# A change to a kernel

A Trainium2 kernel in raw Bass. Each change is traced through the code before it is run; then its result is given, and at the end why.

## The inputs

From the reference program:

~~~python
kernel_name = 'mk_xattn_seq_d1_seqx_r4_ac4c1b'
_drawn_inputs = setup_inputs
def setup_inputs(seed: int=0):
    np.random.seed(seed)
    _w = jnp.asarray
    def _rec_inputs():
        import jax
        import jax.numpy as jnp
        _rk = jax.random.key(seed)
        x = -0.0002928 + 1 * jax.random.normal(jax.random.fold_in(_rk, 1), (8, 256, 256), jnp.float32)
        _lenS = 256 - jax.random.randint(jax.random.fold_in(_rk, 7), (8,), 0, max(1, 256 // 4) + 1, jnp.int32)
        _lenS2 = 256 - jax.random.randint(jax.random.fold_in(_rk, 8), (8,), 0, max(1, 256 // 4) + 1, jnp.int32)
        _ctx_768P = jax.random.normal(jax.random.fold_in(_rk, 11), (8, 16, 192), jnp.float32)
        _ctx_768c = jax.random.dirichlet(jax.random.fold_in(_rk, 511), 0.3 * jnp.ones((16,), jnp.float32), (8, 256))
        _ctx_768t = jnp.einsum('bsk,bkd->bsd', _ctx_768c, _ctx_768P)
        _ctx_768t = _ctx_768t * jax.lax.rsqrt(jnp.mean(jnp.square(_ctx_768t)) + 1e-12) * 0.953939
        ctx_768 = 2.09791e-05 + 1.00001 * (_ctx_768t + 0.3 * jax.random.normal(jax.random.fold_in(_rk, 611), (8, 256, 192), jnp.float32))
        return (x, ctx_768)
    x, ctx_768 = _rec_inputs()
    def _L0_xattn_setup():
        import jax, jax.numpy as jnp
        import numpy as np
        D_Q, D_CTX, N_HEADS, HEAD_DIM = (256, 192, 16, 64)
        INNER = N_HEADS * HEAD_DIM
        EPS = 1e-05
        def _layernorm(x, gamma, beta):
            mu = jnp.mean(x, axis=-1, keepdims=True)
            var = jnp.var(x, axis=-1, keepdims=True)
            return (x - mu) * jax.lax.rsqrt(var + EPS) * gamma + beta
        key = jax.random.key(seed)
        ks = jax.random.split(key, 8)
        B, NQ, NC = (4, 256, 256)
        s_q = 1.0 / np.sqrt(D_Q)
        s_c = 1.0 / np.sqrt(D_CTX)
        s_i = 1.0 / np.sqrt(INNER)
        return {'x': jax.random.normal(ks[0], (B, NQ, D_Q), jnp.float32), 'context': jax.random.normal(ks[1], (B, NC, D_CTX), jnp.float32), 'Wq': jax.random.normal(ks[2], (D_Q, INNER), jnp.float32) * s_q, 'Wk': jax.random.normal(ks[3], (D_CTX, INNER), jnp.float32) * s_c, 'Wv': jax.random.normal(ks[4], (D_CTX, INNER), jnp.float32) * s_c, 'Wo': jax.random.normal(ks[5], (INNER, D_Q), jnp.float32) * s_i, 'bo': jnp.zeros((D_Q,), jnp.float32), 'gamma': jnp.ones((D_Q,), jnp.float32), 'beta': jnp.zeros((D_Q,), jnp.float32)}
    _L0_xattn_all = _L0_xattn_setup()
    _L0_xattn_in = {k: v for k, v in _L0_xattn_all.items() if k in ('Wq', 'Wk', 'Wv', 'Wo', 'bo', 'gamma', 'beta')}
    del _L0_xattn_all
    return {'x': x, 'ctx_768': ctx_768, 'L0_xattn_Wq': _L0_xattn_in['Wq'], 'L0_xattn_Wk': _L0_xattn_in['Wk'], 'L0_xattn_Wv': _L0_xattn_in['Wv'], 'L0_xattn_Wo': _L0_xattn_in['Wo'], 'L0_xattn_bo': _L0_xattn_in['bo'], 'L0_xattn_gamma': _L0_xattn_in['gamma'], 'L0_xattn_beta': _L0_xattn_in['beta']}
def setup_inputs(seed=0):
    import zlib
    import numpy as np
    out = dict(_drawn_inputs(seed))
    spreads = {'L0_xattn_bo': (0.0, 0.1), 'L0_xattn_gamma': (1.0, 0.2), 'L0_xattn_beta': (0.0, 0.309)}
    factors = {}
    for name, (base, spread) in spreads.items():
        noise = np.random.default_rng([zlib.crc32(name.encode()), seed]).standard_normal(out[name].shape)
        drawn = base * np.exp(spread * noise) if base else spread * noise
        out[name] = jnp.asarray(drawn.astype(out[name].dtype))
    for name, factor in factors.items():
        out[name] = (out[name] * factor).astype(out[name].dtype)
    return out
~~~

## The kernel

This version passes the check below. Parts that the changes do not touch are left out, as marked.

~~~python
import concourse.bass as bass
from concourse import mybir
from contextlib import ExitStack
def cross_attention_block(nc, x, ctx_in, w_q, w_k, w_v, w_o, b_o, gamma, beta, out):
    fp32 = mybir.dt.float32
    fp32r = mybir.dt.float32r
    ALU = mybir.AluOpType
    ACT = mybir.ActivationFunctionType
    AX = mybir.AxisListType.X
    P = 128
    SEQS, ROWS, D = x.shape
    D_CTX = ctx_in.shape[2]
    INNER = w_q.shape[1]
    HEAD = 64
    HALF = P // 2
    PAIRS = INNER // P
    RT = ROWS // P
    DT = D // P
    EPS = 1e-5
    SCALE = HEAD ** -0.5
    GROUP = 4
    BATCH = 2
    HEADS = 2 * BATCH
    PER_SEQ = PAIRS // BATCH
    STEPS = SEQS * PER_SEQ
    LOOP_FROM, LOOP_STEPS, LOOPS = 2, 2 * PER_SEQ, 3
    LAST = STEPS + 2
    CT = 3
    CREST = D_CTX - P
    x_v = x.rearrange("b (r p) d -> b p r d", p=P)
    c_v = ctx_in.rearrange("b (r p) d -> b p r d", p=P)
# ... lines 32 to 52 stand in the diff
            return ctx.enter_context(nc.sbuf_tensor(name, shape, dt))
        def bank(name):
            return ctx.enter_context(nc.psum_tensor(name, [P, 512], fp32))
        def sem(name):
            return ctx.enter_context(nc.semaphore(name))
        w_raw = sb("w_raw", [P, TILES, INNER])
        w_hi = sb("w_hi", [P, TILES, INNER], fp32r)
        w_lo = sb("w_lo", [P, TILES, INNER], fp32r)
        ident = sb("ident", [P, P])
        gamma_c = sb("gamma_c", [P, DT])
        beta_c = sb("beta_c", [P, DT])
        bo_b = sb("bo_b", [P, D])
        neg_half = sb("neg_half", [P, RT])
        x_in = sb("x_in", [P, 2, RT, D])
        c_in = sb("c_in", [P, 2, RT, D_CTX])
        bn = sb("bn", [P, RT, 6])
        mean_var = sb("mean_var", [P, RT, 2])
        var_eps = sb("var_eps", [P, RT])
        rstd = sb("rstd", [P, RT])
        x_norm = sb("x_norm", [P, RT, D])
        x_bias = sb("x_bias", [P, 2, RT, D])
        h_full = sb("h_full", [P, DT, ROWS])
        h_hi = sb("h_hi", [P, 2, DT, ROWS], fp32r)
        h_lo = sb("h_lo", [P, 2, DT, ROWS], fp32r)
        c_t = sb("c_t", [P, 2, CT, ROWS], fp32r)
        qk_hi = sb("qk_hi", [P, BATCH, 2, ROWS], fp32r)
        qk_lo = sb("qk_lo", [P, BATCH, 2, ROWS], fp32r)
        v_sb = sb("v_sb", [P, 2, RT, GROUP * P])
        neg_max = sb("neg_max", [P, HEADS, RT])
        sums = sb("sums", [P, HEADS, RT])
        inv = sb("inv", [P, HEADS, RT])
        prob = sb("prob", [P, HEADS, RT, ROWS])
        prob_t = sb("prob_t", [P, HEADS, RT, ROWS])
        mix_hi = sb("mix_hi", [P, BATCH, ROWS], fp32r)
        mix_lo = sb("mix_lo", [P, BATCH, ROWS], fp32r)
        y_sb = sb("y_sb", [P, 2, RT, D])
        st_ps = [bank(f"st{e}_ps") for e in range(HEADS)]
        mix_ps = bank("mix_ps")
        o_ps = bank("o_ps")
        w0_ps = bank("w0_ps")
        w1_ps = bank("w1_ps")
        w_in = [sem(f"w_in{i}") for i in range(len(PIECES))]
        x_loaded = [sem("x_loaded0"), sem("x_loaded1")]
        c_loaded = [sem("c_loaded0"), sem("c_loaded1")]
        small_in = sem("small_in")
        bo_in = sem("bo_in")
        ident_zero = sem("ident_zero")
        consts_ready = sem("consts_ready")
        w_hi_ready = sem("w_hi_ready")
        w_lo_ready = sem("w_lo_ready")
        w_lo_pool_ready = sem("w_lo_pool_ready")
        stats_done = sem("stats_done")
        aggr_done = sem("aggr_done")
        var_ready = sem("var_ready")
        rstd_ready = sem("rstd_ready")
        x_norm_ready = sem("x_norm_ready")
        x_bias_ready = sem("x_bias_ready")
# ... lines 110 to 115 stand in the diff
        c_lo_ready = sem("c_lo_ready")
        projected = sem("projected")
        qk_hi_ready = sem("qk_hi_ready")
        qk_lo_ready = sem("qk_lo_ready")
        v_made = sem("v_made")
        v_ready = sem("v_ready")
        scores_made = sem("scores_made")
        max_ready = sem("max_ready")
        prob_ready = sem("prob_ready")
        inv_ready = sem("inv_ready")
        scaled = sem("scaled")
        turned = sem("turned")
        prob_t_ready = [sem("prob_t_ready_even"), sem("prob_t_ready_odd")]
        mixed = sem("mixed")
        mix_hi_ready = sem("mix_hi_ready")
        mix_lo_ready = sem("mix_lo_ready")
        o_added = sem("o_added")
        y_ready = sem("y_ready")
        y_free = [sem("y_free0"), sem("y_free1")]
        block = ctx.enter_context(nc.Block())
        def of_seq(u, offset, first=0):
            b, rest = divmod(u - offset, PER_SEQ)
            return b if rest == 0 and first <= b < SEQS else None
        def walk(engine, step):
            for u in range(-1, LOOP_FROM):
                step(u, lambda n: 0)
            with engine.Fori(0, LOOPS) as turn:
                for u in range(LOOP_FROM, LOOP_FROM + LOOP_STEPS):
                    step(u, lambda n: turn * n)
            for u in range(LOOP_FROM + LOOP_STEPS * LOOPS, LAST):
                step(u, lambda n: 0)
        def weights_ready(engine, n):
            engine.wait_ge(w_hi_ready, n)
            lo = sum(1 for piece in LO_VECTOR if piece < n)
            if lo:
                engine.wait_ge(w_lo_ready, lo)
# ... lines 152 to 158 stand in the diff
                return n if isinstance(n, int) else sp.snap(n)
            def load_weight(n):
                i, c0, c1 = PIECES[n]
                dst = w_raw[:, i, c0:c1]
                if i in (Q0, Q0 + 1):
                    sp.dma_start(dst, w_q[(i - Q0) * P:(i - Q0 + 1) * P, c0:c1])\
                        .then_inc(w_in[n], 16)
                elif i < O0:
                    w = w_k if i < Q0 else w_v
                    if i in (K0, V0):
                        sp.dma_start(dst, w[0:P, c0:c1]).then_inc(w_in[n], 16)
                    else:
                        for half in range(2):
                            sp.dma_start(w_raw[half * HALF:(half + 1) * HALF, i, c0:c1],
                                         w[P:D_CTX, c0:c1]).then_inc(w_in[n], 16)
                else:
                    first = ((i - O0) * GROUP + c0 // D) * P
# ... lines 176 to 187 left out
            for n in range(10, len(PIECES)):
                load_weight(n)
            def step(u, turns):
                b = of_seq(u, LOAD, 2)
                if b is not None:
# ... lines 193 to 198 left out
                b = of_seq(u, PUT)
                if b is not None:
                    sequence, added = number(b + turns(2)), number(b + 1 + turns(2))
                    sp.wait_ge(y_ready, added)
                    sp.dma_start(y_v[sequence], y_sb[:, b % 2, :, :]).then_inc(y_free[b % 2], 16)
            walk(sp, step)
            for k in range(2):
                sp.wait_ge(y_free[k], 16 * (SEQS // 2 + 1))
        @block.gpsimd
        def _(pool):
            pool.dma_start(gamma_c[:, :], gamma.rearrange("(t p) -> p t", p=P),
                           allow_slow_non_contiguous=True).then_inc(small_in, 16)
            pool.dma_start(beta_c[:, :], beta.rearrange("(t p) -> p t", p=P),
                           allow_slow_non_contiguous=True).then_inc(small_in, 16)
            nc.gpsimd.memset(ident[:, :], 0.0).then_inc(ident_zero, 1)
            nc.gpsimd.memset(neg_half[:, :], -0.5).then_inc(ident_zero, 1)
            pool.wait_ge(ident_zero, 2)
# ... lines 216 to 222 stand in the diff
                nc.gpsimd.tensor_tensor(w_lo[:, i, c0:c1], w_raw[:, i, c0:c1],
                                        w_hi[:, i, c0:c1].bitcast(fp32), ALU.subtract)\
                    .then_inc(w_lo_pool_ready, 1)
            def deviation(b):
                pool.wait_ge(var_ready, b + 1)
                nc.gpsimd.tensor_tensor(rstd[:, :], var_eps[:, :], neg_half[:, :], ALU.pow)\
                    .then_inc(rstd_ready, 1)
            def bias(b):
                for r in range(RT):
                    last = nc.gpsimd.tensor_tensor(x_bias[:, b % 2, r, :], x_in[:, b % 2, r, :],
# ... lines 233 to 242 stand in the diff
                    deviation(b)
                if 0 <= u < STEPS:
                    for e in range(HEADS):
                        pool.wait_ge(inv_ready, HEADS * u + e + 1)
                        for r in range(RT):
                            last = nc.gpsimd.tensor_scalar(prob[:, e, r, :], prob[:, e, r, :],
                                                           inv[:, e, r:r + 1], SCALE,
                                                           ALU.mult, ALU.mult)
# ... lines 251 to 259 stand in the diff
                                                ALU.subtract).then_inc(h_lo_ready, 1)
                    if b >= 2:
                        pool.wait_ge(y_ready, b - 1)
                    pool.wait_ge(x_norm_ready, b + 1)
                    bias(b)
            for u in range(-1, LAST):
                step(u, lambda n: 0)
        @block.scalar
        def _(act):
            act.dma_start(c_in[:, 0, :, :], c_v[0]).then_inc(c_loaded[0], 16)
            def weight_hi(n):
                i, c0, c1 = PIECES[n]
                act.wait_ge(w_in[n], 32 if i in (K0 + 1, V0 + 1) else 16)
                nc.scalar.activation(w_hi[:, i, c0:c1], w_raw[:, i, c0:c1], ACT.Copy)\
                    .then_inc(w_hi_ready, 1)
            def context_hi(b, ps):
                nc.scalar.activation(c_t[:, b % 2, 0, :], ps[:, 0:ROWS], ACT.Copy)
                nc.scalar.activation(c_t[HALF:P, b % 2, 1, :], ps[HALF:P, ROWS:2 * ROWS], ACT.Copy)\
                    .then_inc(c_hi_ready, 1)
            def hidden(b, ps):
                for d in range(DT):
                    last = nc.scalar.activation(h_full[:, d, :], ps[:, d * ROWS:(d + 1) * ROWS],
# ... lines 282 to 301 stand in the diff
                    context_hi(b, w1_ps)
                b = of_seq(u, SPLIT_H, 1)
                if b is not None:
                    act.wait_ge(h_lo_ready, DT * b + turns(4))
                    act.wait_ge(x_turned, b + 1 + turns(2))
                    hidden(b, w1_ps)
                def probabilities(e):
                    if 0 <= u < STEPS:
                        act.wait_ge(max_ready, HEADS * u + e + 1 + turns(32))
                        for r in range(RT):
                            last = nc.scalar.activation(prob[:, e, r, :],
                                                        st_ps[e][:, r * ROWS:(r + 1) * ROWS],
                                                        ACT.Exp, bias=neg_max[:, e, r:r + 1],
                                                        accum_out=sums[:, e, r:r + 1])
                        last.then_inc(prob_ready, 1)
                def keys_hi(a):
                    t = BATCH * u + BATCH + a
                    if t < BATCH * STEPS:
                        act.wait_ge(projected, t + 1 + turns(16))
# ... lines 321 to 327 stand in the diff
                    nc.scalar.activation(mix_hi[:, :, :].rearrange("p a b -> p (a b)"),
# ... lines 329 to 336 stand in the diff
                    if u >= 1:
                        act.wait_ge(mixed, u + turns(8))
                    for e in range(0, HEADS, 2):
                        act.wait_ge(turned, HEADS * u + e + 1 + turns(32))
                        nc.scalar.activation(prob_t[:, e, :, :].rearrange("p a b -> p (a b)"),
                                             st_ps[e][:, :], ACT.Copy)\
                            .then_inc(prob_t_ready[0], 1)
            walk(act, step)
        @block.vector
        def _(dve):
            for k in range(2):
                nc.vector.memset(y_sb[:, k, :, :], 0.0).then_inc(y_free[k], 16)
            def weight_lo(n):
                i, c0, c1 = PIECES[n]
                dve.wait_ge(w_hi_ready, n + 1)
                nc.vector.tensor_tensor(w_lo[:, i, c0:c1], w_raw[:, i, c0:c1],
                                        w_hi[:, i, c0:c1].bitcast(fp32), ALU.subtract)\
                    .then_inc(w_lo_ready, 1)
            def statistics(b, turns):
                k = b % 2
                dve.wait_ge(x_loaded[k], 16 * (b // 2 + 1) + turns(16))
                for r in range(RT):
                    last = nc.vector.bn_stats(bn[:, r, :], x_in[:, k, r, :])
                last.then_inc(stats_done, 1)
                dve.wait_ge(stats_done, b + 1 + turns(2))
                nc.vector.memset(var_eps[:, :], 0.0)
                for r in range(RT):
                    last = nc.vector.bn_aggr(mean_var[:, r, :], bn[:, r, :])
                last.then_inc(aggr_done, 1)
                dve.wait_ge(aggr_done, b + 1 + turns(2))
                nc.vector.tensor_scalar(var_eps[:, :], mean_var[:, :, 1], EPS, None, ALU.add)\
                    .then_inc(var_ready, 1)
            def norm(b, turns):
                dve.wait_ge(rstd_ready, b + 1 + turns(2))
                for r in range(RT):
                    last = nc.vector.tensor_scalar(x_norm[:, r, :], x_in[:, b % 2, r, :],
                                                   mean_var[:, r, 0:1], rstd[:, r:r + 1],
                                                   ALU.subtract, ALU.mult)
                last.then_inc(x_norm_ready, 1)
            def context_lo(b, ps, turns):
                dve.wait_ge(c_hi_ready, b + 1 + turns(2))
                nc.vector.tensor_tensor(c_t[:, b % 2, 2, :], ps[:, 0:ROWS],
                                        c_t[:, b % 2, 0, :].bitcast(fp32), ALU.subtract)
                nc.vector.tensor_tensor(c_t[0:HALF, b % 2, 1, :], ps[HALF:P, ROWS:2 * ROWS],
# ... lines 381 to 397 stand in the diff
                    k = b % 2
                    dve.wait_ge(y_free[k], 16 * (b // 2 + 1) + turns(16))
                    dve.wait_ge(x_bias_ready, b + 1 + turns(2))
                    dve.wait_ge(o_added, PER_SEQ * (b + 1) + turns(8))
                    nc.vector.tensor_tensor(y_sb[:, k, :, :].rearrange("p a b -> p (a b)"),
                                            o_ps[:, :],
                                            x_bias[:, k, :, :].rearrange("p a b -> p (a b)"),
                                            ALU.add).then_inc(y_ready, 1)
                def maximum(e):
                    if 0 <= u < STEPS:
                        dve.wait_ge(scores_made, HEADS * u + e + 1 + turns(32))
                        nc.vector.tensor_reduce(neg_max[:, e, :],
                                                st_ps[e][:, :].rearrange("p (r j) -> p r j", r=RT),
                                                AX, ALU.max, negate=True).then_inc(max_ready, 1)
                def inverse(e):
                    if 0 <= u < STEPS:
                        dve.wait_ge(prob_ready, HEADS * u + e + 1 + turns(32))
                        nc.vector.reciprocal(inv[:, e, :], sums[:, e, :]).then_inc(inv_ready, 1)
                def keys_lo(a):
                    t = BATCH * u + BATCH + a
                    if t < BATCH * STEPS:
                        dve.wait_ge(qk_hi_ready, t + 1 + turns(16))
                        nc.vector.tensor_tensor(qk_lo[:, a, :, :].rearrange("p a b -> p (a b)"),
                                                (w0_ps, w1_ps)[a][:, :],
                                                qk_hi[:, a, :, :].rearrange("p a b -> p (a b)")
                                                .bitcast(fp32), ALU.subtract)\
                            .then_inc(qk_lo_ready, 1)
                maximum(0)
                maximum(1)
                b = of_seq(u, SPLIT_C, 1)
                if b is not None:
                    context_lo(b, w1_ps, turns)
                maximum(2)
# ... lines 431 to 436 stand in the diff
                                            mix_ps[:, :],
                                            mix_hi[:, :, :].rearrange("p a b -> p (a b)")
# ... lines 439 to 450 stand in the diff
                for n in LO_VECTOR_LATE.get(u, ()):
                    weight_lo(n)
                if 0 <= u < STEPS:
                    if u >= 1:
                        dve.wait_ge(mixed, u + turns(8))
                    for e in range(1, HEADS, 2):
                        dve.wait_ge(turned, HEADS * u + e + 1 + turns(32))
                        nc.vector.tensor_copy(prob_t[:, e, :, :].rearrange("p a b -> p (a b)"),
                                              st_ps[e][:, :]).then_inc(prob_t_ready[1], 1)
# ... lines 460 to 469 stand in the diff
            def context_products(first):
                tiles = ((0, 0), (1, 1), (0, 2))
                return [(w_hi, first + i, k) for i, k in tiles] + \
                       [(w_lo, first + i, k) for i, k in tiles[:2]]
            def keep_warm():
                for _ in range(WARM):
                    nc.tensor.transpose(o_ps[:, 0:P], ident[:, :], ident[:, :])
            def turn_c(b, ps):
                for d, first in enumerate((0, D_CTX - P)):
                    for r in range(RT):
                        last = nc.tensor.transpose(
# ... lines 481 to 491 stand in the diff
                for a in range(BATCH):
                    pe.wait_ge(qk_lo_ready, BATCH * u + a + 1 + turns(16))
                    if u >= 1:
                        for h in range(2):
                            pe.wait_ge(prob_t_ready[h], BATCH * (u - 1) + a + 1 + turns(16))
                    passes = ((qk_hi, qk_hi), (qk_hi, qk_lo), (qk_lo, qk_hi))
                    for r in range(RT):
                        for n, (q, key) in enumerate(passes):
                            for h in range(2):
                                own = slice(h * HALF, (h + 1) * HALF)
                                last = nc.tensor.matmul(
                                    st_ps[2 * a + h][:, r * ROWS:(r + 1) * ROWS],
                                    q[own, a, 1, r * P:(r + 1) * P], key[own, a, 0, :],
                                    start=n == 0, stop=n == len(passes) - 1)
                                if r == RT - 1 and n == len(passes) - 1:
                                    last.then_inc(scores_made, 1)
            def mix(w, turns):
                pe.wait_ge(v_ready, RT * (w // RT) + RT + turns(8))
                if w >= 1:
                    pe.wait_ge(mix_lo_ready, w + turns(8))
                for a in range(BATCH):
                    for h in range(2):
                        pe.wait_ge(prob_t_ready[h], BATCH * w + a + 1 + turns(16))
                    p = (BATCH * w + a) % GROUP
                    for j in range(RT):
                        for h in range(2):
                            last = nc.tensor.matmul(
                                mix_ps[h * HALF:(h + 1) * HALF, a * ROWS:(a + 1) * ROWS],
                                v_sb[:, w // RT % 2, j, p * P + h * HALF:p * P + (h + 1) * HALF],
# ... lines 521 to 549 stand in the diff
                    weights_ready(pe, FOR_O[w])
                if s == 0 and b >= 1:
                    pe.wait_ge(y_ready, b + turns(2))
                pe.wait_ge(mix_lo_ready, w + 1 + turns(8))
                for a in range(BATCH):
                    o, cols = divmod(BATCH * s + a, GROUP)
                    cols = slice(cols * D, (cols + 1) * D)
                    for r in range(RT):
                        passes = ((mix_hi, w_hi), (mix_lo, w_hi), (mix_hi, w_lo))
                        for n, (m, wt) in enumerate(passes):
                            last = nc.tensor.matmul(
                                o_ps[:, r * D:(r + 1) * D], m[:, a, r * P:(r + 1) * P],
                                wt[:, O0 + o, cols], start=s == 0 and a == 0 and n == 0 and r == 0,
                                stop=s == PER_SEQ - 1 and a == BATCH - 1 and n == 2,
                                skip_group_check=True)
                last.then_inc(o_added, 1)
            def turn(u, turns):
                for e in range(HEADS):
                    pe.wait_ge(scaled, HEADS * u + e + 1 + turns(32))
                    for r in range(RT):
                        for j in range(RT):
                            last = nc.tensor.transpose(
                                st_ps[e][:, j * ROWS + r * P:j * ROWS + (r + 1) * P],
                                prob[:, e, r, j * P:(j + 1) * P], ident[:, :])
                    last.then_inc(turned, 1)
            def values(n, turns):
                g, j = divmod(n, RT)
# ... lines 577 to 583 stand in the diff
                                            w[:, i, half * PIECE:(half + 1) * PIECE],
                                            start=m == 0, stop=m == len(passes) - 1,
                                            skip_group_check=True)
                last.then_inc(v_made, 1)
            pe.wait_ge(consts_ready, 1)
            keep_warm()
            pe.wait_ge(c_loaded[0], 16)
# ... lines 591 to 598 stand in the diff
                if 1 <= u <= STEPS:
# ... lines 600 to 634 stand in the diff
_OUTS = [((8, 256, 256), "float32")]
def kernel(**inputs):
    import numpy as _np
    import concourse.bacc as _bacc
    from concourse import mybir as _mybir
    from concourse.bass_utils import run_bass_kernel_spmd as _run
    nc = _bacc.Bacc("TRN2", target_bir_lowering=False, num_devices=1)
    arrays, args = {}, []
    for name in _INS:
        a = _np.ascontiguousarray(inputs[name])
        arrays[f"in_{name}_dram"] = a
        args.append(nc.dram_tensor(f"in_{name}_dram", a.shape, _mybir.dt.from_np(a.dtype), kind="ExternalInput").ap())
    for i, (shape, dtype) in enumerate(_OUTS):
        dt = _mybir.dt.from_np(_np.dtype(dtype))
        args.append(nc.dram_tensor(f"out_{i}_dram", shape, dt, kind="ExternalOutput").ap())
    cross_attention_block(nc, *args)
    r = _run(nc, [arrays], core_ids=[0])
    return r.results[0]["out_0_dram"]
~~~

## The check

Each version is built for the chip and then run in the instruction-level simulator with its race detector on. The run must end, and the outputs must be finite and agree with the reference within bounds. A version can fail by a data race, a semaphore race, a deadlock, NaN or inf, wrong values, a read of memory that it has not written, or a refusal by the build. The simulator fills memory that was never written with NaN and refuses most reads of bytes that still belong to an earlier tile.

## Change 1, to the kernel above

~~~diff
--- before.py
+++ after.py
@@ -32,21 +32,21 @@
     y_v = out.rearrange("b (r p) d -> b p r d", p=P)
     K0, Q0, V0, O0, TILES = 0, 2, 4, 6, 8
     QUART, PIECE = INNER // 4, INNER // 2
-    PIECES = [(i, 0, QUART) for i in (K0, K0 + 1, Q0, Q0 + 1)]
+    QK_TILES = (K0, K0 + 1, Q0, Q0 + 1)
+    PIECES = [(i, 0, QUART) for i in QK_TILES] + [(i, QUART, PIECE) for i in QK_TILES]
     PIECES += [(i, 0, PIECE) for i in (V0, V0 + 1)]
-    PIECES += [(i, QUART, PIECE) for i in (K0, K0 + 1, Q0, Q0 + 1)]
+    PIECES += [(i, PIECE, INNER) for i in QK_TILES]
     PIECES += [(O0, 0, PIECE)]
-    PIECES += [(i, PIECE, INNER) for i in (K0, K0 + 1, Q0, Q0 + 1)]
     PIECES += [(i, PIECE, INNER) for i in (V0, V0 + 1)]
     PIECES += [(O0, PIECE, INNER), (O0 + 1, 0, PIECE), (O0 + 1, PIECE, INNER)]
-    FOR_QK = {0: 4, 2: 10, 4: 15}
-    FOR_V = {0: 6, 1: 17}
-    FOR_O = {0: 11, 1: 18, 2: 19, 3: 20}
-    LO_VECTOR = (0, 1, 4, 5, 6, 7, 10, 13, 14, 15, 16)
-    LO_POOL = (2, 3, 8, 9, 11, 12, 17, 18, 19)
-    HI_LATE = {-1: (6, 7, 8, 9), 0: (10, 11, 12, 13, 14), 1: (15, 16, 17, 18, 19)}
-    LO_VECTOR_LATE = {-1: (4, 5, 6, 7), 0: (10, 13, 14), 1: (15, 16)}
-    LO_POOL_LATE = {-1: (8, 9), 0: (11, 12), 1: (17, 18, 19)}
+    FOR_QK = {0: (2, 4), 2: (6, 8), 4: (12, 14)}
+    FOR_V = {0: 10, 1: 17}
+    FOR_O = {0: 15, 1: 18, 2: 19, 3: 20}
+    LO_VECTOR = (0, 4, 5, 8, 9, 10, 11, 14, 15, 16)
+    LO_POOL = (1, 2, 3, 6, 7, 12, 13, 17, 18, 19)
+    HI_LATE = {0: (10, 11), 1: (14, 15, 16), 2: (17,), 3: (18, 19)}
+    LO_VECTOR_LATE = {0: (10, 11), 1: (14, 15, 16)}
+    LO_POOL_LATE = {0: (12, 13), 2: (17,), 3: (18, 19)}
     WARM = 6
     with ExitStack() as ctx:
         def sb(name, shape, dt=fp32):
@@ -110,6 +110,8 @@
         x_turned = sem("x_turned")
         c_turned = sem("c_turned")
         h_full_ready = sem("h_full_ready")
+        h_hi_first = sem("h_hi_first")
+        h_second = sem("h_second")
         h_hi_ready = sem("h_hi_ready")
         h_lo_ready = sem("h_lo_ready")
         c_hi_ready = sem("c_hi_ready")
@@ -152,7 +154,7 @@
             lo = sum(1 for piece in LO_POOL if piece < n)
             if lo:
                 engine.wait_ge(w_lo_pool_ready, lo)
-        LOAD, STATS, NORM, SPLIT_C, SPLIT_H, PUT = -6, -5, -4, -3, -2, PER_SEQ + 1
+        LOAD, STATS, TURN_C, NORM, SPLIT_C, SPLIT_H, PUT = -6, -4, -4, -3, -3, -2, PER_SEQ + 1
         @block.sync
         def _(sp):
             def number(n):
@@ -216,7 +218,6 @@
             nc.gpsimd.affine_select(out=ident[:, :], in_=ident[:, :], compare_op=ALU.not_equal,
                                     fill=1.0, base=0, pattern=[[-1, P]], channel_multiplier=1)\
                 .then_inc(consts_ready, 1)
-            pool.dma_start(bo_b[:, :], b_o.partition_broadcast(P)).then_inc(bo_in, 16)
             def weight_lo(n):
                 i, c0, c1 = PIECES[n]
                 pool.wait_ge(w_hi_ready, n + 1)
@@ -233,10 +234,9 @@
                                                    bo_b[:, :], ALU.add)
                 last.then_inc(x_bias_ready, 1)
             deviation(0)
-            for n in (2, 3):
+            pool.dma_start(bo_b[:, :], b_o.partition_broadcast(P)).then_inc(bo_in, 16)
+            for n in (1, 2, 3, 6, 7):
                 weight_lo(n)
-            pool.wait_ge(bo_in, 16)
-            bias(0)
             def step(u, turns):
                 b = of_seq(u, NORM, 1)
                 if b is not None:
@@ -251,9 +251,12 @@
                         last.then_inc(scaled, 1)
                 for n in LO_POOL_LATE.get(u, ()):
                     weight_lo(n)
+                if u == 1:
+                    pool.wait_ge(bo_in, 16)
+                    bias(0)
                 b = of_seq(u, SPLIT_H, 1)
                 if b is not None:
-                    pool.wait_ge(h_hi_ready, DT * b + DT)
+                    pool.wait_ge(h_hi_ready, DT * b)
                     for d in range(DT):
                         nc.gpsimd.tensor_tensor(h_lo[:, b % 2, d, :], h_full[:, d, :],
                                                 h_hi[:, b % 2, d, :].bitcast(fp32),
@@ -282,20 +285,28 @@
                                                 ACT.Identity, bias=beta_c[:, d:d + 1],
                                                 scale=gamma_c[:, d:d + 1])
                     last.then_inc(h_full_ready, 1)
+            weight_hi(0)
             act.wait_ge(c_turned, 1)
             context_hi(0, st_ps[0])
-            weight_hi(0)
-            weight_hi(1)
+            for n in (1, 2, 3):
+                weight_hi(n)
             act.wait_ge(small_in, 32)
             act.wait_ge(x_turned, 1)
-            hidden(0, st_ps[1])
-            for n in range(2, 6):
-                weight_hi(n)
+            nc.scalar.activation(h_full[:, 0, :], st_ps[1][:, 0:ROWS], ACT.Identity,
+                                 bias=beta_c[:, 0:1], scale=gamma_c[:, 0:1])\
+                .then_inc(h_full_ready, 1)
+            act.wait_ge(h_full_ready, 1)
+            nc.scalar.activation(h_hi[:, 0, 0, :], h_full[:, 0, :], ACT.Copy)\
+                .then_inc(h_hi_first, 1)
+            weight_hi(4)
+            weight_hi(5)
             def step(u, turns):
-                if 0 <= u < STEPS:
-                    act.wait_ge(v_made, u + 1 + turns(8))
-                    nc.scalar.activation(v_sb[:, u // RT % 2, u % RT, :], w0_ps[:, :], ACT.Copy)\
+                def values_out(n):
+                    act.wait_ge(v_made, n + 1 + turns(8))
+                    nc.scalar.activation(v_sb[:, n // RT % 2, n % RT, :], w0_ps[:, :], ACT.Copy)\
                         .then_inc(v_ready, 1)
+                if 1 <= u < STEPS:
+                    values_out(u)
                 b = of_seq(u, SPLIT_C, 1)
                 if b is not None:
                     act.wait_ge(c_turned, b + 1 + turns(2))
@@ -321,7 +332,11 @@
                         nc.scalar.activation(qk_hi[:, a, :, :].rearrange("p a b -> p (a b)"),
                                              (w0_ps, w1_ps)[a][:, :], ACT.Copy)\
                             .then_inc(qk_hi_ready, 1)
+                if u == 1:
+                    weight_hi(12)
                 probabilities(0)
+                if u == 1:
+                    weight_hi(13)
                 probabilities(1)
                 if 1 <= u <= STEPS:
                     act.wait_ge(mixed, u + turns(8))
@@ -329,8 +344,16 @@
                                          mix_ps[:, :], ACT.Copy).then_inc(mix_hi_ready, 1)
                 probabilities(2)
                 keys_hi(0)
+                if u == -1:
+                    weight_hi(6)
+                    weight_hi(7)
                 probabilities(3)
                 keys_hi(1)
+                if u == -1:
+                    weight_hi(8)
+                    weight_hi(9)
+                if u == 0:
+                    values_out(0)
                 for n in HI_LATE.get(u, ()):
                     weight_hi(n)
                 if 0 <= u < STEPS:
@@ -381,17 +404,22 @@
                                         c_t[HALF:P, b % 2, 1, :].bitcast(fp32), ALU.subtract)\
                     .then_inc(c_lo_ready, 1)
             statistics(0, lambda n: 0)
+            weight_lo(0)
             norm(0, lambda n: 0)
             context_lo(0, st_ps[0], lambda n: 0)
-            for n in (0, 1):
-                weight_lo(n)
-            for d in range(DT):
-                dve.wait_ge(h_full_ready, d + 1)
-                nc.vector.tensor_copy(h_hi[:, 0, d, :], h_full[:, d, :]).then_inc(h_hi_ready, 1)
-                dve.wait_ge(h_hi_ready, d + 1)
-                nc.vector.tensor_tensor(h_lo[:, 0, d, :], h_full[:, d, :],
-                                        h_hi[:, 0, d, :].bitcast(fp32), ALU.subtract)\
-                    .then_inc(h_lo_ready, 1)
+            dve.wait_ge(small_in, 32)
+            dve.wait_ge(x_turned, 1)
+            nc.vector.tensor_scalar(h_full[:, 1, :], st_ps[2][:, 0:ROWS], gamma_c[:, 1:2],
+                                    beta_c[:, 1:2], ALU.mult, ALU.add).then_inc(h_second, 1)
+            dve.wait_ge(h_second, 1)
+            nc.vector.tensor_copy(h_hi[:, 0, 1, :], h_full[:, 1, :]).then_inc(h_second, 1)
+            dve.wait_ge(h_second, 2)
+            nc.vector.tensor_tensor(h_lo[:, 0, 1, :], h_full[:, 1, :],
+                                    h_hi[:, 0, 1, :].bitcast(fp32), ALU.subtract)
+            dve.wait_ge(h_hi_first, 1)
+            nc.vector.tensor_tensor(h_lo[:, 0, 0, :], h_full[:, 0, :],
+                                    h_hi[:, 0, 0, :].bitcast(fp32), ALU.subtract)\
+                .then_inc(h_lo_ready, DT)
             def step(u, turns):
                 b = of_seq(u, PUT)
                 if b is not None:
@@ -431,6 +459,13 @@
                 inverse(0)
                 maximum(3)
                 inverse(1)
+                if u == 0:
+                    weight_lo(8)
+                    weight_lo(9)
+                b = of_seq(u, NORM, 1)
+                if b is not None:
+                    dve.wait_ge(x_turned, b + turns(2))
+                    norm(b, turns)
                 if 1 <= u <= STEPS:
                     dve.wait_ge(mix_hi_ready, u + turns(8))
                     nc.vector.tensor_tensor(mix_lo[:, :, :].rearrange("p a b -> p (a b)"),
@@ -439,12 +474,16 @@
                                             .bitcast(fp32), ALU.subtract)\
                         .then_inc(mix_lo_ready, 1)
                 inverse(2)
+                if u == -1:
+                    weight_lo(4)
                 keys_lo(0)
+                if u == -1:
+                    weight_lo(5)
                 inverse(3)
                 b = of_seq(u, SPLIT_H, 1)
                 if b is not None:
                     for d in range(DT):
-                        dve.wait_ge(h_full_ready, DT * b + d + 1 + turns(4))
+                        dve.wait_ge(h_full_ready, DT * b + d + turns(4))
                         nc.vector.tensor_copy(h_hi[:, b % 2, d, :], h_full[:, d, :])\
                             .then_inc(h_hi_ready, 1)
                 keys_lo(1)
@@ -460,10 +499,6 @@
                 b = of_seq(u, STATS, 1)
                 if b is not None:
                     statistics(b, turns)
-                b = of_seq(u, NORM, 1)
-                if b is not None:
-                    dve.wait_ge(x_turned, b + turns(2))
-                    norm(b, turns)
             walk(dve, step)
         @block.tensor
         def _(pe):
@@ -481,11 +516,11 @@
                             ps[:, d * ROWS + r * P:d * ROWS + (r + 1) * P],
                             c_in[:, b % 2, r, first:first + P], ident[:, :])
                 last.then_inc(c_turned, 1)
-            def turn_x(ps):
+            def turn_x(banks, apart):
                 for d in range(DT):
                     for r in range(RT):
                         last = nc.tensor.transpose(
-                            ps[:, d * ROWS + r * P:d * ROWS + (r + 1) * P],
+                            banks[d][:, d * apart + r * P:d * apart + (r + 1) * P],
                             x_norm[:, r, d * P:(d + 1) * P], ident[:, :])
                 last.then_inc(x_turned, 1)
             def scores(u, turns):
@@ -521,29 +556,33 @@
                                 prob_t[:, 2 * a + h, j, :], start=j == 0, stop=j == RT - 1,
                                 skip_group_check=True)
                 last.then_inc(mixed, 1)
-            def project(t, a, turns):
+            def project(t, a, turns, keys=True, queries=True):
                 b, p = divmod(t, PAIRS)
                 ps = (w0_ps, w1_ps)[a]
                 cols = slice(p * P, (p + 1) * P)
-                if t in FOR_QK:
-                    weights_ready(pe, FOR_QK[t])
-                if p == 0:
-                    pe.wait_ge(c_lo_ready, b + 1 + turns(2))
-                passes = context_products(K0)
-                for n, (w, i, k) in enumerate(passes):
-                    nc.tensor.matmul(ps[:, 0:ROWS], w[:, i, cols], c_t[:, b % 2, k, :],
-                                     start=n == 0, stop=n == len(passes) - 1,
-                                     skip_group_check=True)
-                passes = [(w_hi, d, h_hi) for d in range(DT)] + [(w_lo, d, h_hi) for d in range(DT)]
-                passes += [(w_hi, d, h_lo) for d in range(DT)]
-                if p == 0:
-                    pe.wait_ge(h_lo_ready, DT * b + DT + turns(4))
-                for n, (w, d, h) in enumerate(passes):
-                    last = nc.tensor.matmul(ps[:, ROWS:2 * ROWS], w[:, Q0 + d, cols],
-                                            h[:, b % 2, d, :],
-                                            start=n == 0, stop=n == len(passes) - 1,
-                                            skip_group_check=True)
-                last.then_inc(projected, 1)
+                if keys:
+                    if t in FOR_QK:
+                        weights_ready(pe, FOR_QK[t][0])
+                    if p == 0:
+                        pe.wait_ge(c_lo_ready, b + 1 + turns(2))
+                    passes = context_products(K0)
+                    for n, (w, i, k) in enumerate(passes):
+                        nc.tensor.matmul(ps[:, 0:ROWS], w[:, i, cols], c_t[:, b % 2, k, :],
+                                         start=n == 0, stop=n == len(passes) - 1,
+                                         skip_group_check=True)
+                if queries:
+                    if t in FOR_QK:
+                        weights_ready(pe, FOR_QK[t][1])
+                    if p == 0:
+                        pe.wait_ge(h_lo_ready, DT * b + DT + turns(4))
+                    passes = [(w, d, h) for w, h in ((w_hi, h_hi), (w_lo, h_hi), (w_hi, h_lo))
+                              for d in range(DT)]
+                    for n, (w, d, h) in enumerate(passes):
+                        last = nc.tensor.matmul(ps[:, ROWS:2 * ROWS], w[:, Q0 + d, cols],
+                                                h[:, b % 2, d, :],
+                                                start=n == 0, stop=n == len(passes) - 1,
+                                                skip_group_check=True)
+                    last.then_inc(projected, 1)
             def output(w, turns):
                 b, s = divmod(w, PER_SEQ)
                 if w in FOR_O:
@@ -577,7 +616,10 @@
                 b, half = divmod(g, 2)
                 if j == 0 and g in FOR_V:
                     weights_ready(pe, FOR_V[g])
-                pe.wait_ge(qk_lo_ready, BATCH * n + 1 + turns(16))
+                if n == 1:
+                    pe.wait_ge(v_ready, 1)
+                else:
+                    pe.wait_ge(qk_lo_ready, BATCH * max(n, 1) + 1 + turns(16))
                 passes = context_products(V0)
                 for m, (w, i, k) in enumerate(passes):
                     last = nc.tensor.matmul(w0_ps[:, :], c_t[:, b % 2, k, j * P:(j + 1) * P],
@@ -591,8 +633,12 @@
             turn_c(0, st_ps[0])
             keep_warm()
             pe.wait_ge(x_norm_ready, 1)
-            turn_x(st_ps[1])
+            turn_x((st_ps[1], st_ps[2]), 0)
+            for a in range(BATCH):
+                project(a, a, lambda n: 0, queries=False)
             keep_warm()
+            for a in range(BATCH):
+                project(a, a, lambda n: 0, keys=False)
             def step(u, turns):
                 if 0 <= u < STEPS:
                     scores(u, turns)
@@ -600,35 +646,41 @@
                     mix(u - 1, turns)
                 for a in range(BATCH):
                     t = BATCH * u + BATCH + a
-                    if t < BATCH * STEPS:
-                        if a == 0 and u >= 0:
+                    if 0 <= u and t < BATCH * STEPS:
+                        if a == 0 and u >= 1:
                             pe.wait_ge(v_ready, u + 1 + turns(8))
+                        if t == BATCH:
+                            pe.wait_ge(qk_lo_ready, 1)
                         if a == 1:
                             b = of_seq(u, SPLIT_C, 1)
                             if b is not None:
                                 pe.wait_ge(c_lo_ready, b + 1 + turns(2))
                             b = of_seq(u, SPLIT_H, 1)
                             if b is not None:
-                                pe.wait_ge(h_full_ready, DT * b + DT + turns(4))
-                            if t >= BATCH:
-                                pe.wait_ge(qk_lo_ready, t - 1 + turns(16))
+                                pe.wait_ge(h_full_ready, DT * b + 1 + turns(4))
+                            pe.wait_ge(qk_lo_ready, t - 1 + turns(16))
                         project(t, a, turns)
                 if 1 <= u <= STEPS:
                     output(u - 1, turns)
-                if 0 <= u < STEPS:
+                if 1 <= u < STEPS:
                     turn(u, turns)
-                if u + 1 < STEPS:
+                if u == 0:
+                    values(0, turns)
+                elif 1 <= u < STEPS - 1:
                     values(u + 1, turns)
-                b = of_seq(u, NORM, 1)
+                b = of_seq(u, TURN_C, 1)
                 if b is not None:
                     pe.wait_ge(c_loaded[b % 2], 16 * (b // 2 + 1) + turns(16))
                     pe.wait_ge(qk_lo_ready, BATCH * u + HEADS + turns(16))
                     turn_c(b, w1_ps)
-                b = of_seq(u, SPLIT_C, 1)
+                if u == 0:
+                    values(1, turns)
+                    turn(0, turns)
+                b = of_seq(u, NORM, 1)
                 if b is not None:
                     pe.wait_ge(x_norm_ready, b + 1 + turns(2))
                     pe.wait_ge(qk_lo_ready, BATCH * u + HEADS + turns(16))
-                    turn_x(w1_ps)
+                    turn_x((w1_ps, w1_ps), ROWS)
             walk(pe, step)
 _INS = ["x", "ctx_768", "L0_xattn_Wq", "L0_xattn_Wk", "L0_xattn_Wv", "L0_xattn_Wo", "L0_xattn_bo",
         "L0_xattn_gamma", "L0_xattn_beta"]
~~~

### Trace

1. The diff, hunk by hunk.
- `PIECES` is reordered: 0-3 K/Q columns 0:256, 4-7 K/Q 256:512, 8-9 V first half, 10-13 K/Q second half, 14 O0 first half, 15-16 V second half, 17 O0 second half, 18-19 O0+1. The tables `FOR_*`, `LO_*` and `HI_LATE` follow.
- Semaphores `h_hi_first` and `h_second` are added.
- `STATS` -5 to -4, `NORM` -4 to -3, and `TURN_C` = -4 is new.
- Pool: the `bo_b` DMA moves, prologue lows are 1,2,3,6,7, `bias(0)` moves to u == 1, and the `h_hi_ready` wait drops to `DT * b`.
- Act: prologue order changes, half of `hidden(0)` stays, `values_out` is added, and weight_hi calls are spread through the steps.
- Vector: the prologue computes h's second half from `st_ps[2]`; lows are spread; norm moves earlier in its step; `h_full_ready` thresholds fall by one.
- PE: `turn_x` takes banks, `project` is split, first projections and `values(0)`/`values(1)` move.

2. Piece tables. PAIRS = 8, PER_SEQ = 4, STEPS = 32. `FOR_QK` t=2 uses columns 256:384, pieces 4,5 for keys (6) and 6,7 for queries (8). t=4 uses pieces 10,11 (12) and 12,13 (14). V needs 10 and 17. Output w=0..3 needs 14, 17, 18, 19, so 15, 18, 19, 20. All agree. `w_hi_ready` is a count, so act must issue in ascending order: 0; 1,2,3; 4,5; then u=-1: 6,7,8,9; u=0: 10,11; u=1: 12,13,14,15,16; u=2: 17; u=3: 18,19. It is ascending, on a first pass through those steps. Vector issues 0,4,5,8,9,10,11,14,15,16 and pool 1,2,3,6,7,12,13,17,18,19, which match their lists.

3. Are the reduced h counts right? Sequence 0 gives `h_full_ready` 1 and `h_hi_ready` 0. For b=1 `hidden` adds one per d, reaching 2 and 3; vector waits `DT * b + d + turns(4)` = 2, 3, and PE waits `DT * b + 1` = 3. `h_hi_ready` reaches 2, and pool waits `DT * b` = 2. `h_lo_ready` gets DT at once, so act's `DT * b` still holds. The counts close.

4. Prologue banks. `turn_x((st_ps[1], st_ps[2]), 0)` puts d=0 in st1 columns 0:256 and d=1 in st2 columns 0:256. Act reads `st_ps[1][:, 0:ROWS]` and vector `st_ps[2][:, 0:ROWS]`, both after `x_turned` 1 and `small_in` 32. `h_second` orders full, hi and lo on vector; `h_hi_first` orders act's half. Scores overwrite st1 and st2 only after qk_lo, hence after h_lo, which covers both reads.

5. Prologue cycle? Vector `weight_lo(0)` needs act's `weight_hi(0)`. Act's `context_hi` needs `turn_c`, which precedes PE's wait on x_norm. Keys need w_hi 2 and lows 0 and 1; queries need 4 and `h_lo_ready` 2. Each producer comes earlier on its own queue, so nothing circles.

6. Step 0. PE projects t=2 after `qk_lo_ready` 1 and t=3 after 2. `values(0)` waits for 10 highs, five vector lows (8,9 come after `inverse(1)`) and `qk_lo_ready` 3, so w0 is free. Act's `values_out(0)` comes after `keys_hi(1)`; `values(1)` then waits `v_ready` 1. `turn_c` on w1 waits `qk_lo_ready` 4. Vector's lows 10,11 wait on act's late list, which waits only on `values(0)`. No cycle.

7. Step 1. Pool at u=0 ends on `weight_lo(12)` and `weight_lo(13)`, needing act's u=1 highs. Act reaches 13 after `probabilities(0)`, which needs scores(1), and those need nothing further from pool. Pool then runs `deviation(1)` (var_ready 2 comes from vector's u=0), and vector's norm follows `inverse(1)`. `x_turned` 1 protects x_norm. This terminates.

8. `bias(0)` reads `x_in[:, 0]` at u=1, ahead of the reload for b=2 at sync's u=2. The reload's waits stand in left-out lines 193 to 198, so that ordering is not judged.

9. Which steps run once? `walk` unrolls `range(-1, LOOP_FROM)` = -1, 0, 1. It then emits u = 2..9 inside `engine.Fori(0, LOOPS)`, three turns, and unrolls 26..33. Before, `HI_LATE` had keys -1, 0, 1. Now it has `2: (17,), 3: (18, 19)`. Act uses `walk(act, step)`, and `for n in HI_LATE.get(u, ()): weight_hi(n)` has no guard on the turn. Do pieces 17, 18, 19 therefore convert three times, at real steps 2, 10, 18 and 3, 11, 19? Python u is 2 or 3 in the loop body, so yes. Pool is a plain `for u in range(-1, LAST)`, so its late lows run once.

10. Is the repeat ordered against readers? Take turn 1, real step 10. Act waits in `keys_hi(1)` for `projected` 24, then `weight_hi(17)`: `w_in[17]` is long since 16, so it writes `w_hi[:, O0, 512:1024]`. PE at step 10 runs project t=22, 23, the latter giving `projected` 24, and next `output(9)`. There s = 1, BATCH*s + a = 2, 3, o = 0, columns 512:1024: exactly those bytes, read as `w_hi`.

11. Does a wait separate them? `output(9)` waits `mix_lo_ready` 10; that follows `mix_hi_ready`, which act issues before `probabilities(2)`, ahead of the rewrite. Its `weights_ready(pe, FOR_O[w])` has static w = 1 and asks 18, which turn 0 already met (20 reached after u=3). Act's wait before the rewrite is satisfied by an instruction that PE issues before `output(9)`. Neither direction is ordered, and the Trainium skill's architecture page says engines run in parallel and unsynchronised shared access is a hazard. Step 11 repeats it: pieces 18 and 19 are rewritten while `output(10)` reads O0+1 columns 0:512.

12. Would this be harmless? The rewritten bytes have the same values, so wrong numbers would not follow, and the surplus `w_hi_ready` increments only exceed thresholds. The overlap remains an unordered write and read of SBUF, and act reaches it just as PE starts the output products.

13. Weighing: counts, prologue banks and the early dependencies close, with no deadlock seen. The fault is the late highs moved into the hardware loop, which repeats writes to w_hi against PE reads. The forecast is a data race at the second turn.

Verdict before the run: it fails with a data race (chance of passing: 6 in 100).

### Result

The version failed with a data race.

~~~text
RaceCondition: Single-core race (core 0)
READ(w_hi) without proper synchronization with prior op WRITE(w_hi) which is Activation instruction #191, but this READ is only synchronized with Activation instructions through #184.
Prior Instruction I-780 : ACT Activation wait:S[w_in17]>=16 out=[dt.float32r@w_hi_set+6656:[[8192, 128], [1, 512]]] in=[dt.float32@w_raw_set+6656:[[8192, 128], [1, 512]], 0, 1, 0] func=ActivationFunctionType.Copy  update:S[w_hi_ready]++1
Current Instruction I-2318 :  PE Matmult wait:S[mix_lo_ready]>=R[PE_tmp_2265] out=[dt.float32@o_ps_set:[[512, 128], [1, 256]]] in=[dt.float32r@w_hi_set+6656:[[8192, 128], [1, 256]], dt.float32r@mix_hi_set:[[512, 128], [1, 128]]] start_tensor_calc=False stop_tensor_calc=False tile_size=(128, 128) tile_position=(0, 0) 
~~~

## Trying a fix

Steps 9 to 11 found it: `+6656` is `O0`, column 512, so I-780 is piece 17. Recounted, #191 is its turn-1 repeat and #184 the `mix_hi` copy before `mix_lo_ready`. Every `weight_hi` must precede the `Fori`; moving `HI_LATE`'s keys 2 and 3 suffices.

~~~diff
--- before.py
+++ after.py
@@ -45,5 +45,5 @@
     LO_VECTOR = (0, 4, 5, 8, 9, 10, 11, 14, 15, 16)
     LO_POOL = (1, 2, 3, 6, 7, 12, 13, 17, 18, 19)
-    HI_LATE = {0: (10, 11), 1: (14, 15, 16), 2: (17,), 3: (18, 19)}
+    HI_LATE = {0: (10, 11), 1: (14, 15, 16, 17, 18, 19)}
     LO_VECTOR_LATE = {0: (10, 11), 1: (14, 15, 16)}
     LO_POOL_LATE = {0: (12, 13), 2: (17,), 3: (18, 19)}
~~~

Pieces 17, 18 and 19 are now converted once, at unrolled step 1, still in ascending order, so the existing counts 18, 19 and 20 cover `output`. The pool's late lows stay in its plain Python loop. Step 1 on act now waits for three more weight loads, which sync issues before its steps. Turn 0 raised no race; the remaining risk is a fault in later turns or the unrolled tail. Chance of passing: 90 in 100.

The patched version passed the check.

The pass confirms that one conversion of pieces 17 to 19 at step 1, outside `Fori`, removes the race; the patched version was not run on a chip. It cures the fault but gives up the spread of these conversions over steps 2 and 3. "Every `weight_hi` must precede the `Fori`" is too strong: a repeat ordered against `output` would also be race-free. `LOOP_FROM = 4` with `LOOPS = 2` would keep the spread (not run).

## Why change 1 failed

The checker asks that a read and another engine's write of the same bytes be ordered one way or the other, and a static count proves only the first conversion. Before the change `HI_LATE` had only the keys -1, 0 and 1, all unrolled ahead of the loop. Pool walks a plain Python `for`, so its table was not the cause. The repeat rewrites the same values, so likely only the checker objects.

The trace in hindsight. The trace's forecast was right. Step 9 decided it by asking which steps stand inside `Fori`; steps 10 and 11 named the bytes and the missing order.

Step 6 is false in "which waits only on `values(0)`": each `weight_hi(n)` also waits `w_in[n]`. Step 11 counts one piece too many in "pieces 18 and 19 are rewritten while `output(10)` reads O0+1 columns 0:512": only piece 18 is those columns. Piece 19 is 512:1024, read by `output(11)` at step 12, after act's next `mix_hi` copy.

Step 8 left open an order that rests on left-out lines; the patched version's pass suggests that the doubt about `bias(0)` is harmless in the simulator.

To carry over. When one-time work keyed on a step number moves to a later step, check whether that step lies inside a hardware loop: the work then repeats every turn, and a reader's fixed count on a semaphore that only rises, met in the first turn, orders nothing afterwards.
